# Rework of the setup phase: batched layer norm, score rows through one small matmul and a selector broadcast, fp16 split on GpSimd, deeper adjacency prefetch

A Trainium2 kernel in raw Bass, reviewed for correctness before it was run.

## The reference

~~~python
import numpy as np
import jax
import jax.numpy as jnp
def _softmax(x, axis=-1):
    return jax.nn.softmax(x, axis=axis)
def _gelu(x):
    return jax.nn.gelu(x, approximate=True)
def _silu(x):
    return jax.nn.silu(x)
def _sigmoid(x):
    return jax.nn.sigmoid(x)
def _layernorm(x, axis=-1, eps=1e-05):
    m = jnp.mean(x, axis=axis, keepdims=True)
    v = jnp.var(x, axis=axis, keepdims=True)
    return (x - m) / jnp.sqrt(v + eps)
def _scatter_add(tgt, idx, src, axis=0):
    return tgt.at[idx].add(src)
def _segment_sum(src, seg, n):
    return jax.ops.segment_sum(src, seg, n)
kernel_name = 'mk_adj_preln_d1_adj_r2_7c0a4e'
def setup_inputs(seed: int=0):
    np.random.seed(seed)
    _w = jnp.asarray
    def _rec_inputs():
        import jax
        import jax.numpy as jnp
        _gk = jax.random.key(seed)
        x = -0.0002928 + 1 * jax.random.normal(jax.random.fold_in(_gk, 1), (2048, 256), jnp.float32)
        _a = jax.random.bernoulli(jax.random.fold_in(_gk, 2), 0.00195312, (2048, 2048))
        _a = jnp.logical_or(_a, jnp.eye(2048, dtype=bool))
        _af = _a.astype(jnp.float32)
        _af = _af * jax.random.uniform(jax.random.fold_in(_gk, 3), (2048, 2048), jnp.float32, 0.05, 1000000000.0)
        adj = _af
        return (x, adj)
    x, adj = _rec_inputs()
    def _L0_gnn_setup():
        import jax, jax.numpy as jnp
        import numpy as np
        N_HEADS = 4
        N_HIDDEN = 256
        SLOPE = 0.01
        NEG = -1000000000.0
        key = jax.random.key(seed)
        k1, k2, k3, k4 = jax.random.split(key, 4)
        N, F_IN = (4096, 256)
        h = jax.random.normal(k1, (N, F_IN), dtype=jnp.float32)
        W = jax.random.normal(k2, (F_IN, N_HIDDEN * N_HEADS), dtype=jnp.float32) * 0.05
        a = jax.random.normal(k3, (N_HEADS, 2 * N_HIDDEN, 1), dtype=jnp.float32) * 0.05
        adj_mat = jnp.where(jax.random.uniform(k4, (N, N)) < 0.01, 0.0, NEG).astype(jnp.float32)
        return {'h': h, 'adj_mat': adj_mat, 'W': W, 'a': a}
    _L0_gnn_all = _L0_gnn_setup()
    _L0_gnn_in = {k: v for k, v in _L0_gnn_all.items() if k in ('W', 'a')}
    del _L0_gnn_all
    return {'x': x, 'adj': adj, 'L0_gnn_W': _L0_gnn_in['W'], 'L0_gnn_a': _L0_gnn_in['a']}
def reference(x, adj, L0_gnn_W, L0_gnn_a):
    import jax
    import jax.numpy as jnp
    def _L0_gnn_ref(h, adj_mat, W, a):
        import jax, jax.numpy as jnp
        import numpy as np
        N_HEADS = 4
        N_HIDDEN = 256
        SLOPE = 0.01
        NEG = -1000000000.0
        N = h.shape[0]
        ht = (h @ W).reshape(N, N_HEADS, N_HIDDEN).transpose(1, 0, 2)
        a_src = a[:, :N_HIDDEN, 0]
        a_dst = a[:, N_HIDDEN:, 0]
        src = jnp.einsum('hnd,hd->hn', ht, a_src)
        dst = jnp.einsum('hnd,hd->hn', ht, a_dst)
        e = jax.nn.leaky_relu(src[:, :, None] + dst[:, None, :], SLOPE) + adj_mat[None]
        att = jax.nn.softmax(e, axis=-1)
        h_prime = jnp.einsum('hij,hjd->hid', att, ht)
        return h_prime.mean(axis=0)
    h = jnp.maximum(_layernorm(x, axis=-1), 0.0)
    x = x + _L0_gnn_ref(h, adj, L0_gnn_W, L0_gnn_a)
    return x
_drawn_inputs = setup_inputs
def setup_inputs(seed=0):
    import zlib
    import numpy as np
    out = dict(_drawn_inputs(seed))
    spreads = {}
    factors = {}
    for name, (base, spread) in spreads.items():
        noise = np.random.default_rng([zlib.crc32(name.encode()), seed]).standard_normal(out[name].shape)
        drawn = base * np.exp(spread * noise) if base else spread * noise
        out[name] = jnp.asarray(drawn.astype(out[name].dtype))
    for name, factor in factors.items():
        out[name] = (out[name] * factor).astype(out[name].dtype)
    return out
~~~

## The kernel before

This version passed the check below.

~~~python
from contextlib import ExitStack
import concourse.bass as bass
from concourse import mybir
ALU = mybir.AluOpType
ACT = mybir.ActivationFunctionType
F32 = mybir.dt.float32
F16 = mybir.dt.float16
P = 128
EPS = 1e-5
FLT_MAX = 3.4028235e38
SLOPE = 0.01
H_SCALE = 2.0 ** 11
W_SCALE = 2.0 ** 14
def gat_layer(nc, x, adj, W, a, out):
    N, F = x.shape
    HEADS, D2, _ = a.shape
    D = D2 // 2
    TILES = N // P
    KC = F // P
    HALF = TILES // 2
    GROUPS = 2 * HEADS
    NH = HEADS * TILES
    LB = 4
    BATCHES = TILES // LB
    DBLK = N // 2 // 512
    MM_PER_GROUP = KC * TILES // GROUPS
    assert HEADS == 4 and KC == 2 and D == F and N == 2048
    HI_ON_DVE = (3, 7)
    ctx = ExitStack()
    with ctx:
        def sb(name, shape, dt):
            return ctx.enter_context(nc.sbuf_tensor(name, shape, dt))
        def sem(name):
            return ctx.enter_context(nc.semaphore(name))
        dst_rows = sb("dst_rows", [P, HEADS, N], F32)
        h_hi = sb("h_hi", [P, TILES, F], F16)
        h_lo = sb("h_lo", [P, TILES, F], F16)
        w_sb = sb("w_sb", [P, KC, HEADS * D], F32)
        src_col = sb("src_col", [P, NH], F32)
        adj_sb = sb("adj_sb", [P, 2, N], F32)
        biased = sb("biased", [P, 2, N], F32)
        e = sb("e", [P, HEADS, N], F32)
        wt = sb("wt", [P, 2, 2, TILES, HEADS * P], F16)
        u_sb = sb("u_sb", [P, KC, HEADS * P], F32)
        neg_max = sb("neg_max", [P, HEADS], F32)
        row_sum = sb("row_sum", [P, 2, HEADS], F32)
        row_inv = sb("row_inv", [P, 2, HEADS], F32)
        x_res = sb("x_res", [P, 2, F], F32)
        o_sb = sb("o_sb", [P, 2, F], F32)
        ident = sb("ident", [P, P], F32)
        mean_var = sb("mean_var", [P, TILES, 2], F32)
        stats = sb("stats", [P, TILES, 6], F32)
        var_eps = sb("var_eps", [P, TILES], F32)
        std = sb("std", [P, TILES], F32)
        rstd = sb("rstd", [P, TILES], F32)
        newton = sb("newton", [P, TILES], F32)
        wa = sb("wa", [P, KC, 2, HEADS], F32)
        wa_rep = biased[:, 1, 0:KC * HEADS * P].rearrange("p (k h m) -> p k h m", k=KC, h=HEADS)
        x_sb = wt[:, 0, 0, :, :].rearrange("p c m -> p (c m)").bitcast(F32).rearrange("p (t f) -> p t f", t=TILES)
        h_sb = wt[:, 0, 1, :, :].rearrange("p c m -> p (c m)").bitcast(F32).rearrange("p (t f) -> p t f", t=TILES)
        a_sb = wt[:, 1, 0, 0:TILES // 2, :].rearrange("p c m -> p (c m)").bitcast(F32).rearrange(
            "p (h s d) -> p h s d", h=HEADS, s=2)
        prod = wt[:, 1, 1, :, :].bitcast(F32)
        hT = e[:, 2:4, :]
        tp = ctx.enter_context(nc.psum_tensor("tp", [P, 2, HALF * P], F32))
        u_ps = ctx.enter_context(nc.psum_tensor("u_ps", [P, KC, HEADS * P], F32))
        f_ps = ctx.enter_context(nc.psum_tensor("f_ps", [P, HEADS, D], F32))
        pair = [u_ps[:, :, :].rearrange("p k m -> p (k m)"), f_ps[:, :, :].rearrange("p h d -> p (h d)")]
        src_ps = tp[:, 0, 0:NH]
        x_batch_in = [sem(f"x_batch_in{k}") for k in range(BATCHES)]
        w_in = sem("w_in")
        a_in = sem("a_in")
        adj_in = [sem(f"adj_in{u}") for u in range(2)]
        x_res_in = [sem(f"x_res_in{u}") for u in range(2)]
        out_written = [sem(f"out_written{u}") for u in range(2)]
        ident_zero = sem("ident_zero")
        ident_ready = sem("ident_ready")
        ln_step = sem("ln_step")
        var_ready = sem("var_ready")
        std_ready = sem("std_ready")
        z_ready = sem("z_ready")
        h_ready = sem("h_ready")
        hT_in_psum = sem("hT_in_psum")
        hT_ready = sem("hT_ready")
        h_split = sem("h_split")
        wa_done = sem("wa_done")
        wa_ready = sem("wa_ready")
        src_in_psum = sem("src_in_psum")
        src_ready = sem("src_ready")
        dst_in_psum = sem("dst_in_psum")
        dst_ready = sem("dst_ready")
        relu_done = sem("relu_done")
        biased_done = sem("biased_done")
        max_done = sem("max_done")
        exp_done = sem("exp_done")
        transposed = sem("transposed")
        hi_by_act = sem("hi_by_act")
        hi_by_dve = sem("hi_by_dve")
        lo_done = sem("lo_done")
        u_done = sem("u_done")
        u_copied = sem("u_copied")
        final_done = sem("final_done")
        inv_step = sem("inv_step")
        inv_done = sem("inv_done")
        acc_step = sem("acc_step")
        acc_done = sem("acc_done")
        block = ctx.enter_context(nc.Block())
        def wait(eng, s, count):
            if not (isinstance(count, int) and count <= 0):
                eng.wait_ge(s, count)
        x_t = x.rearrange("(t p) f -> p t f", p=P)
        @block.sync
        def _(sp):
            for k in range(BATCHES):
                sp.dma_start(x_sb[:, LB * k:LB * (k + 1), :], x_t[:, LB * k:LB * (k + 1), :]).then_inc(
                    x_batch_in[k], 16)
            def load_tile(t, u):
                wait(sp, biased_done, HEADS * (t - 1))
                sp.dma_start(adj_sb[:, u, :], adj[bass.ts(t, P), :]).then_inc(adj_in[u], 16)
                wait(sp, acc_done, t - 1)
                sp.dma_start(x_res[:, u, :], x[bass.ts(t, P), :]).then_inc(x_res_in[u], 16)
            def store_tile(t, u):
                sp.wait_ge(acc_done, t + 1)
                sp.dma_start(out[bass.ts(t, P), :], o_sb[:, u, :]).then_inc(out_written[u], 16)
            load_tile(0, 0)
            load_tile(1, 1)
            with sp.Fori(1, TILES // 2) as p:
                for u in range(2):
                    sp.wait_ge(biased_done, HEADS * (2 * p + u - 1))
                    sp.dma_start(adj_sb[:, u, :], adj[bass.ts(2 * p + u, P), :]).then_inc(adj_in[u], 16)
                    sp.wait_ge(acc_done, 2 * p + u - 1)
                    sp.dma_start(out[bass.ts(2 * p + u - 2, P), :], o_sb[:, u, :]).then_inc(out_written[u], 16)
                    sp.dma_start(x_res[:, u, :], x[bass.ts(2 * p + u, P), :]).then_inc(x_res_in[u], 16)
            store_tile(TILES - 2, 0)
            store_tile(TILES - 1, 1)
            for u in range(2):
                sp.wait_ge(out_written[u], 16 * (TILES // 2))
        @block.gpsimd
        def _(pool):
            nc.gpsimd.memset(ident[:, :], 0.0).then_inc(ident_zero, 1)
            pool.wait_ge(ident_zero, 1)
            nc.gpsimd.affine_select(out=ident[:, :], in_=ident[:, :], compare_op=ALU.not_equal, fill=1.0,
                                    base=0, pattern=[[-1, P]], channel_multiplier=1).then_inc(ident_ready, 1)
            def add_bias(n, h, u, p):
                if h == 0:
                    pool.wait_ge(adj_in[u], 16 * (p + 1))
                wait(pool, max_done, n - 1)
                nc.gpsimd.tensor_tensor(biased[:, h % 2, :], adj_sb[:, u, :], dst_rows[:, h, :],
                                        ALU.add).then_inc(biased_done, 1)
            for n in range(2 * HEADS):
                if n < HEADS:
                    pool.wait_ge(dst_ready, 2 * n + 2)
                if n == 1:
                    pool.wait_ge(dst_ready, 2 * HEADS)
                add_bias(n, n % HEADS, n // HEADS, 0)
            with pool.Fori(1, TILES // 2) as p:
                for u in range(2):
                    for h in range(HEADS):
                        add_bias(HEADS * (2 * p + u) + h, h, u, p)
        @block.tensor
        def _(pe):
            def transpose_group(t, g):
                h, half = g // 2, g % 2
                pe.wait_ge(exp_done, HEADS * t + h + 1)
                wait(pe, lo_done, GROUPS * t + g - 1)
                for b in range(HALF):
                    c = HALF * half + b
                    last = pe.transpose(tp[:, g % 2, b * P:(b + 1) * P], e[:, h, c * P:(c + 1) * P], ident[:, :])
                last.then_inc(transposed, 1)
            def weighted_sum(t, u, g):
                f, quarter = g // (GROUPS // KC), g % (GROUPS // KC)
                if g == 0:
                    pe.wait_ge(lo_done, GROUPS * t + GROUPS - 1)
                if g == 2:
                    pe.wait_ge(lo_done, GROUPS * t + GROUPS)
                if quarter == 0:
                    wait(pe, u_copied, KC * (t - 1) + f + 1)
                for c in range(MM_PER_GROUP * quarter, MM_PER_GROUP * (quarter + 1)):
                    hi = h_hi[:, c, f * P:(f + 1) * P]
                    lo = h_lo[:, c, f * P:(f + 1) * P]
                    pe.matmul(u_ps[:, f, :], hi, wt[:, u, 0, c, :], start=(c == 0), stop=False)
                    pe.matmul(u_ps[:, f, :], hi, wt[:, u, 1, c, :], start=False, stop=False)
                    last = pe.matmul(u_ps[:, f, :], lo, wt[:, u, 0, c, :], start=False, stop=(c == TILES - 1))
                if quarter == GROUPS // KC - 1:
                    last.then_inc(u_done, 1)
            def final_products(t):
                pe.wait_ge(u_copied, KC * (t + 1))
                wait(pe, acc_done, t)
                for h in range(HEADS):
                    for k in range(KC):
                        last = pe.matmul(f_ps[:, h, :], u_sb[:, k, h * P:(h + 1) * P], w_sb[:, k, h * D:(h + 1) * D],
                                         start=(k == 0), stop=(k == KC - 1))
                last.then_inc(final_done, 1)
            def step(t, u, transposes=True, sums=True, finals=True):
                for g in range(GROUPS):
                    if transposes:
                        transpose_group(t, g)
                    if sums:
                        weighted_sum(t - 1, 1 - u, g)
                    if finals and g == 1:
                        final_products(t - 2)
            pe.wait_ge(ident_ready, 1)
            for k in range(BATCHES):
                pe.wait_ge(h_ready, k + 1)
                wait(pe, hT_ready, k - 1)
                for f in range(KC):
                    for b in range(LB):
                        at = (f * LB + b) * P
                        last = pe.transpose(pair[k % 2][:, at:at + P], h_sb[:, LB * k + b, f * P:(f + 1) * P],
                                            ident[:, :])
                last.then_inc(hT_in_psum, 1)
            pe.wait_ge(hT_ready, BATCHES)
            pe.wait_ge(wa_ready, 1)
            for t in range(TILES):
                for k in range(KC):
                    last = pe.matmul(src_ps[:, HEADS * t:HEADS * (t + 1)], hT[:, k, t * P:(t + 1) * P],
                                     wa[:, k, 0, :], start=(k == 0), stop=(k == KC - 1))
            last.then_inc(src_in_psum, 1)
            for r in range(2 * HEADS):
                h, half = r // 2, r % 2
                wait(pe, dst_ready, r - 1)
                for b in range(DBLK):
                    j = (half * DBLK + b) * 512
                    for k in range(KC):
                        last = pe.matmul(pair[r % 2][:, b * 512:(b + 1) * 512], wa_rep[:, k, h, :],
                                         hT[:, k, j:j + 512], start=(k == 0), stop=(k == KC - 1))
                last.then_inc(dst_in_psum, 1)
            pe.wait_ge(h_split, 1)
            pe.wait_ge(dst_ready, 2 * HEADS)
            step(0, 0, sums=False, finals=False)
            step(1, 1, finals=False)
            with pe.Fori(1, TILES // 2) as p:
                for u in range(2):
                    step(2 * p + u, u)
            step(TILES, 0, transposes=False)
            step(TILES + 1, 1, transposes=False, sums=False)
        @block.scalar
        def _(act):
            act.dma_start(w_sb[:, :, :], W.rearrange("(k p) n -> p k n", p=P)).then_inc(w_in, 16)
            act.dma_start(a_sb.rearrange("p h s d -> p (h s d)"), a.rearrange("h d o -> o (h d)").to_broadcast(
                [P, HEADS * 2 * D])).then_inc(a_in, 16)
            act.wait_ge(var_ready, 1)
            nc.scalar.activation(std[:, :], var_eps[:, :], ACT.Sqrt).then_inc(std_ready, 1)
            for k in range(BATCHES):
                act.wait_ge(z_ready, k + 1)
                nc.scalar.activation(h_sb[:, LB * k:LB * (k + 1), :], x_sb[:, LB * k:LB * (k + 1), :],
                                     ACT.Relu).then_inc(h_ready, 1)
                act.wait_ge(hT_in_psum, k + 1)
                nc.scalar.copy(hT[:, :, 512 * k:512 * (k + 1)],
                               pair[k % 2].rearrange("p (f j) -> p f j", f=KC)).then_inc(hT_ready, 1)
            def relu(n, h):
                if isinstance(n, int) and n < HEADS:
                    act.wait_ge(dst_ready, 2 * h + 2)
                    if n == 0:
                        act.wait_ge(src_ready, 1)
                    if n == 2:
                        act.wait_ge(dst_ready, 2 * HEADS)
                wait(act, transposed, 2 * (n - HEADS) + 2)
                nc.scalar.activation(e[:, h, :], dst_rows[:, h, :], ACT.Relu, bias=src_col[:, bass.ds(n, 1)],
                                     scale=(1 - SLOPE) / SLOPE).then_inc(relu_done, 1)
            def exp(n, h, u, t):
                act.wait_ge(max_done, n + 1)
                if h == 0:
                    wait(act, inv_done, t)
                nc.scalar.activation(e[:, h, :], e[:, h, :], ACT.Exp, bias=neg_max[:, h:h + 1], scale=-1.0,
                                     accum_out=row_sum[:, u, h:h + 1]).then_inc(exp_done, 1)
            def split_hi(t, u, g):
                h, half = g // 2, g % 2
                act.wait_ge(transposed, GROUPS * t + g + 1)
                if g == 0:
                    wait(act, u_done, KC * (t - 1))
                nc.scalar.activation(wt[:, u, 0, HALF * half:HALF * (half + 1), h * P:(h + 1) * P],
                                     tp[:, g % 2, :].rearrange("p (c i) -> p c i", c=HALF),
                                     ACT.Copy, scale=W_SCALE).then_inc(hi_by_act, 1)
            def copy_u(t, f):
                act.wait_ge(u_done, KC * t + f + 1)
                wait(act, final_done, t)
                nc.scalar.copy(u_sb[:, f, :], u_ps[:, f, :]).then_inc(u_copied, 1)
            def slot(t, u, h):
                if 2 * h not in HI_ON_DVE:
                    split_hi(t, u, 2 * h)
                static = isinstance(t, int)
                if h == 0 and not (static and t < 2):
                    copy_u(t - 2, 1)
                if h == 2 and not (static and t < 1):
                    copy_u(t - 1, 0)
                h1, h3 = (h + 1) % HEADS, (h + 3) % HEADS
                n = HEADS * t + h
                if not (static and n + 1 >= NH):
                    exp(n + 1, h1, u if h1 else 1 - u, t)
                if 2 * h + 1 not in HI_ON_DVE:
                    split_hi(t, u, 2 * h + 1)
                if not (static and n + 3 >= NH):
                    relu(n + 3, h3)
            relu(0, 0)
            relu(1, 1)
            exp(0, 0, 0, 0)
            relu(2, 2)
            for t in range(2):
                for h in range(HEADS):
                    slot(t, t, h)
            with act.Fori(1, TILES // 2 - 1) as p:
                for u in range(2):
                    for h in range(HEADS):
                        slot(2 * p + u, u, h)
            for t in range(TILES - 2, TILES):
                for h in range(HEADS):
                    slot(t, t % 2, h)
            copy_u(TILES - 2, 1)
            copy_u(TILES - 1, 0)
            copy_u(TILES - 1, 1)
        @block.vector
        def _(dve):
            steps = [0]
            def link(ins):
                steps[0] += 1
                ins.then_inc(ln_step, 1)
                dve.wait_ge(ln_step, steps[0])
            for k in range(BATCHES):
                dve.wait_ge(x_batch_in[k], 16)
                for t in range(LB * k, LB * (k + 1)):
                    last = nc.vector.bn_stats(stats[:, t, :], x_sb[:, t, :])
            link(last)
            for t in range(TILES):
                last = nc.vector.bn_aggr(mean_var[:, t, :], stats[:, t, :])
            link(last)
            nc.vector.tensor_scalar(var_eps[:, :], mean_var[:, :, 1], EPS, None, ALU.add).then_inc(var_ready, 1)
            dve.wait_ge(w_in, 16)
            dve.wait_ge(a_in, 16)
            for k in range(KC):
                for s in range(2):
                    for h in range(HEADS):
                        last = nc.vector.tensor_tensor_reduce(
                            prod[:, (2 * k + s) * HEADS + h, :], w_sb[:, k, h * D:(h + 1) * D], a_sb[:, h, s, :], 1.0, 0.0, ALU.mult, ALU.add,
                            wa[:, k, s, h:h + 1])
            last.then_inc(wa_done, 1)
            dve.wait_ge(std_ready, 1)
            link(nc.vector.reciprocal(rstd[:, :], std[:, :]))
            link(nc.vector.tensor_tensor(newton[:, :], rstd[:, :], rstd[:, :], ALU.mult))
            link(nc.vector.tensor_tensor(newton[:, :], newton[:, :], var_eps[:, :], ALU.mult))
            link(nc.vector.tensor_scalar(newton[:, :], newton[:, :], -0.5, 1.5, ALU.mult, ALU.add))
            link(nc.vector.tensor_tensor(rstd[:, :], rstd[:, :], newton[:, :], ALU.mult))
            for k in range(BATCHES):
                for t in range(LB * k, LB * (k + 1)):
                    last = nc.vector.tensor_scalar(x_sb[:, t, :], x_sb[:, t, :], mean_var[:, t, 0:1],
                                                   rstd[:, t:t + 1], ALU.subtract, ALU.mult)
                last.then_inc(z_ready, 1)
            dve.wait_ge(wa_done, 1)
            nc.vector.tensor_copy(wa_rep[:, :, :, :].rearrange("p k h m -> p (k h) m") if False else
                                  wa_rep[:, :, :, :],
                                  wa[:, :, 1, :].unsqueeze(3).to_broadcast([P, KC, HEADS, P])).then_inc(wa_ready, 1)
            def copy_dst(r):
                h, half = r // 2, r % 2
                dve.wait_ge(dst_in_psum, r + 1)
                nc.vector.tensor_scalar(dst_rows[:, h, half * (N // 2):(half + 1) * (N // 2)], pair[r % 2], SLOPE,
                                        None, ALU.mult).then_inc(dst_ready, 1)
            def wait_scores(n):
                dve.wait_ge(relu_done, n + 1)
                dve.wait_ge(biased_done, n + 1)
                wait(dve, exp_done, n - HEADS + 1)
            def scores(h):
                nc.vector.tensor_tensor_reduce(e[:, h, :], e[:, h, :], biased[:, h % 2, :], -1.0, FLT_MAX, ALU.add,
                                               ALU.min, neg_max[:, h:h + 1]).then_inc(max_done, 1)
            dve.wait_ge(src_in_psum, 1)
            nc.vector.tensor_scalar(src_col[:, :], src_ps, 1 - SLOPE, None, ALU.mult).then_inc(src_ready, 1)
            copy_dst(0)
            copy_dst(1)
            dve.wait_ge(h_ready, BATCHES)
            link(nc.vector.tensor_scalar(h_hi[:, :, :], h_sb[:, :, :], H_SCALE, None, ALU.mult))
            copy_dst(2)
            copy_dst(3)
            nc.vector.scalar_tensor_tensor(
                h_lo[:, :, :].rearrange("p t f -> p (t f)"), h_sb[:, :, :].rearrange("p t f -> p (t f)"), H_SCALE,
                h_hi[:, :, :].rearrange("p t f -> p (t f)"), ALU.mult, ALU.subtract).then_inc(h_split, 1)
            wait_scores(0)
            scores(0)
            copy_dst(4)
            copy_dst(5)
            copy_dst(6)
            copy_dst(7)
            wait_scores(1)
            scores(1)
            def act_his(g):
                return sum(1 for k in range(g + 1) if k not in HI_ON_DVE)
            def split(t, u, g):
                h, half = g // 2, g % 2
                hi = wt[:, u, 0, HALF * half:HALF * (half + 1), h * P:(h + 1) * P]
                lo = wt[:, u, 1, HALF * half:HALF * (half + 1), h * P:(h + 1) * P]
                group = tp[:, g % 2, :].rearrange("p (c i) -> p c i", c=HALF)
                if g == 0:
                    wait(dve, u_done, KC * (t - 1))
                if g in HI_ON_DVE:
                    dve.wait_ge(transposed, GROUPS * t + g + 1)
                    nc.vector.tensor_scalar(hi, group, W_SCALE, None, ALU.mult).then_inc(hi_by_dve, 1)
                    dve.wait_ge(hi_by_dve, len(HI_ON_DVE) * t + HI_ON_DVE.index(g) + 1)
                else:
                    dve.wait_ge(hi_by_act, act_his(GROUPS - 1) * t + act_his(g))
                nc.vector.scalar_tensor_tensor(lo, group, W_SCALE, hi, ALU.mult, ALU.subtract).then_inc(lo_done, 1)
            def invert_sums(t, u):
                dve.wait_ge(exp_done, HEADS * (t + 1))
                wait(dve, acc_done, t - 1)
                nc.vector.tensor_scalar(row_inv[:, u, :], row_sum[:, u, :], HEADS * H_SCALE * W_SCALE, None,
                                        ALU.mult).then_inc(inv_step, 1)
                dve.wait_ge(inv_step, t + 1)
                nc.vector.reciprocal(row_inv[:, u, :], row_inv[:, u, :]).then_inc(inv_done, 1)
            def output(t, u, p):
                dve.wait_ge(final_done, t + 1)
                dve.wait_ge(inv_done, t + 1)
                dve.wait_ge(x_res_in[u], 16 * (p + 1))
                wait(dve, out_written[u], 16 * p)
                for h in range(HEADS):
                    last = nc.vector.scalar_tensor_tensor(
                        o_sb[:, u, :], f_ps[:, h, :], row_inv[:, u, h:h + 1], x_res[:, u, :] if h == 0 else o_sb[:, u, :],
                        ALU.mult, ALU.add)
                    if h < HEADS - 1:
                        last.then_inc(acc_step, 1)
                        dve.wait_ge(acc_step, (HEADS - 1) * t + h + 1)
                last.then_inc(acc_done, 1)
            def slot(t, u, p, h):
                static = isinstance(t, int)
                n = HEADS * t + h
                more = not (static and n + 2 >= NH)
                h2 = (h + 2) % HEADS
                if more:
                    wait_scores(n + 2)
                split(t, u, 2 * h)
                if more:
                    scores(h2)
                split(t, u, 2 * h + 1)
                if h == 0 and not (static and t < 1):
                    invert_sums(t - 1, 1 - u)
                if h == 1 and not (static and t < 2):
                    output(t - 2, u, p - 1)
            for t in range(2):
                for h in range(HEADS):
                    slot(t, t, 0, h)
            with dve.Fori(1, TILES // 2 - 1) as p:
                for u in range(2):
                    for h in range(HEADS):
                        slot(2 * p + u, u, p, h)
            for t in range(TILES - 2, TILES):
                for h in range(HEADS):
                    slot(t, t % 2, t // 2, h)
            invert_sums(TILES - 1, 1)
            output(TILES - 2, 0, TILES // 2 - 1)
            output(TILES - 1, 1, TILES // 2 - 1)
_INS = ['x', 'adj', 'L0_gnn_W', 'L0_gnn_a']
def kernel(**inputs):
    import numpy as _np
    import concourse.bacc as _bacc
    from concourse import mybir as _mybir
    from concourse.bass_utils import run_bass_kernel_spmd as _run
    nc = _bacc.Bacc("TRN2", target_bir_lowering=False, num_devices=1)
    arrays, args = {}, []
    for name in _INS:
        arr = _np.ascontiguousarray(inputs[name])
        arrays[f"in_{name}_dram"] = arr
        args.append(nc.dram_tensor(f"in_{name}_dram", arr.shape, _mybir.dt.from_np(arr.dtype), kind="ExternalInput").ap())
    out = nc.dram_tensor("out_dram", inputs['x'].shape, _mybir.dt.float32, kind="ExternalOutput").ap()
    gat_layer(nc, *args, out)
    r = _run(nc, [arrays], core_ids=[0])
    return r.results[0]["out_dram"]
~~~

## The change

The setup before the tile loop is pipelined in four-tile batches, so statistics, normalisation, transposes and the hi/lo fp16 split overlap. Layer norm and ReLU become one ScalarE activation with per-partition scale and bias, and the fp16 scale 2^11 is folded into `rstd`. All eight src/dst score rows come from one [8, N] matmul. A one-hot selector then spreads the dst rows over the partitions, and small transposes give the src columns. The sync engine also loads adjacency tiles two ahead.

~~~diff
--- before.py
+++ after.py
@@ -53,10 +53,12 @@
         var_eps = sb("var_eps", [P, TILES], F32)
         std = sb("std", [P, TILES], F32)
         rstd = sb("rstd", [P, TILES], F32)
         newton = sb("newton", [P, TILES], F32)
-        wa = sb("wa", [P, KC, 2, HEADS], F32)
-        wa_rep = biased[:, 1, 0:KC * HEADS * P].rearrange("p (k h m) -> p k h m", k=KC, h=HEADS)
+        shift = sb("shift", [P, TILES], F32)
+        wa = sb("wa", [P, KC, 2 * HEADS], F32)
+        rows = sb("rows", [2 * HEADS, N], F32)
+        pick = sb("pick", [2 * HEADS, HEADS, P], F32)
         x_sb = wt[:, 0, 0, :, :].rearrange("p c m -> p (c m)").bitcast(F32).rearrange("p (t f) -> p t f", t=TILES)
         h_sb = wt[:, 0, 1, :, :].rearrange("p c m -> p (c m)").bitcast(F32).rearrange("p (t f) -> p t f", t=TILES)
         a_sb = wt[:, 1, 0, 0:TILES // 2, :].rearrange("p c m -> p (c m)").bitcast(F32).rearrange(
             "p (h s d) -> p h s d", h=HEADS, s=2)
@@ -65,9 +67,10 @@
         tp = ctx.enter_context(nc.psum_tensor("tp", [P, 2, HALF * P], F32))
         u_ps = ctx.enter_context(nc.psum_tensor("u_ps", [P, KC, HEADS * P], F32))
         f_ps = ctx.enter_context(nc.psum_tensor("f_ps", [P, HEADS, D], F32))
         pair = [u_ps[:, :, :].rearrange("p k m -> p (k m)"), f_ps[:, :, :].rearrange("p h d -> p (h d)")]
-        src_ps = tp[:, 0, 0:NH]
+        src_ps = tp[:, 0, 0:TILES * 2 * HEADS].rearrange("p (t c) -> p t c", t=TILES)
+        rows_ps = tp[:, :, :].rearrange("p a m -> p (a m)")[0:2 * HEADS, :]
         x_batch_in = [sem(f"x_batch_in{k}") for k in range(BATCHES)]
         w_in = sem("w_in")
         a_in = sem("a_in")
         adj_in = [sem(f"adj_in{u}") for u in range(2)]
@@ -77,15 +80,18 @@
         ident_ready = sem("ident_ready")
         ln_step = sem("ln_step")
         var_ready = sem("var_ready")
         std_ready = sem("std_ready")
-        z_ready = sem("z_ready")
+        norm_ready = sem("norm_ready")
         h_ready = sem("h_ready")
         hT_in_psum = sem("hT_in_psum")
         hT_ready = sem("hT_ready")
         h_split = sem("h_split")
-        wa_done = sem("wa_done")
+        h_hi_ready = sem("h_hi_ready")
         wa_ready = sem("wa_ready")
+        pick_ready = sem("pick_ready")
+        rows_in_psum = sem("rows_in_psum")
+        rows_ready = sem("rows_ready")
         src_in_psum = sem("src_in_psum")
         src_ready = sem("src_ready")
         dst_in_psum = sem("dst_in_psum")
         dst_ready = sem("dst_ready")
@@ -113,35 +119,51 @@
         def _(sp):
             for k in range(BATCHES):
                 sp.dma_start(x_sb[:, LB * k:LB * (k + 1), :], x_t[:, LB * k:LB * (k + 1), :]).then_inc(
                     x_batch_in[k], 16)
-            def load_tile(t, u):
+            sp.dma_start(a_sb.rearrange("p h s d -> p (h s d)"), a.rearrange("h d o -> o (h d)").to_broadcast(
+                [P, HEADS * 2 * D])).then_inc(a_in, 16)
+            def load_adj(t, u):
                 wait(sp, biased_done, HEADS * (t - 1))
                 sp.dma_start(adj_sb[:, u, :], adj[bass.ts(t, P), :]).then_inc(adj_in[u], 16)
-                wait(sp, acc_done, t - 1)
+            def load_x(t, u):
                 sp.dma_start(x_res[:, u, :], x[bass.ts(t, P), :]).then_inc(x_res_in[u], 16)
-            def store_tile(t, u):
+            def store(t, u):
                 sp.wait_ge(acc_done, t + 1)
                 sp.dma_start(out[bass.ts(t, P), :], o_sb[:, u, :]).then_inc(out_written[u], 16)
-            load_tile(0, 0)
-            load_tile(1, 1)
-            with sp.Fori(1, TILES // 2) as p:
+            for t in range(2):
+                load_adj(t, t)
+                load_x(t, t)
+            for t in range(2, 4):
+                load_adj(t, t % 2)
+            with sp.Fori(1, TILES // 2 - 1) as p:
                 for u in range(2):
-                    sp.wait_ge(biased_done, HEADS * (2 * p + u - 1))
-                    sp.dma_start(adj_sb[:, u, :], adj[bass.ts(2 * p + u, P), :]).then_inc(adj_in[u], 16)
-                    sp.wait_ge(acc_done, 2 * p + u - 1)
-                    sp.dma_start(out[bass.ts(2 * p + u - 2, P), :], o_sb[:, u, :]).then_inc(out_written[u], 16)
-                    sp.dma_start(x_res[:, u, :], x[bass.ts(2 * p + u, P), :]).then_inc(x_res_in[u], 16)
-            store_tile(TILES - 2, 0)
-            store_tile(TILES - 1, 1)
+                    store(2 * p + u - 2, u)
+                    load_x(2 * p + u, u)
+                    load_adj(2 * p + u + 2, u)
+            for t in range(TILES - 2, TILES):
+                store(t - 2, t % 2)
+                load_x(t, t % 2)
+            for t in range(TILES - 2, TILES):
+                store(t, t % 2)
             for u in range(2):
                 sp.wait_ge(out_written[u], 16 * (TILES // 2))
         @block.gpsimd
         def _(pool):
             nc.gpsimd.memset(ident[:, :], 0.0).then_inc(ident_zero, 1)
             pool.wait_ge(ident_zero, 1)
             nc.gpsimd.affine_select(out=ident[:, :], in_=ident[:, :], compare_op=ALU.not_equal, fill=1.0,
                                     base=0, pattern=[[-1, P]], channel_multiplier=1).then_inc(ident_ready, 1)
+            pool.wait_ge(ident_ready, 1)
+            nc.gpsimd.tensor_copy(pick[:, :, :], ident[0:2 * HEADS, HEADS:2 * HEADS].unsqueeze(2).to_broadcast(
+                [2 * HEADS, HEADS, P])).then_inc(pick_ready, 1)
+            for k in range(BATCHES):
+                batch = slice(LB * k, LB * (k + 1))
+                pool.wait_ge(h_ready, k + 1)
+                nc.gpsimd.tensor_copy(h_hi[:, batch, :], h_sb[:, batch, :]).then_inc(h_hi_ready, 1)
+                pool.wait_ge(h_hi_ready, k + 1)
+                nc.gpsimd.tensor_tensor(h_lo[:, batch, :], h_sb[:, batch, :], h_hi[:, batch, :],
+                                        ALU.subtract).then_inc(h_split, 1)
             def add_bias(n, h, u, p):
                 if h == 0:
                     pool.wait_ge(adj_in[u], 16 * (p + 1))
                 wait(pool, max_done, n - 1)
@@ -149,10 +171,8 @@
                                         ALU.add).then_inc(biased_done, 1)
             for n in range(2 * HEADS):
                 if n < HEADS:
                     pool.wait_ge(dst_ready, 2 * n + 2)
-                if n == 1:
-                    pool.wait_ge(dst_ready, 2 * HEADS)
                 add_bias(n, n % HEADS, n // HEADS, 0)
             with pool.Fori(1, TILES // 2) as p:
                 for u in range(2):
                     for h in range(HEADS):
@@ -208,25 +228,34 @@
                         at = (f * LB + b) * P
                         last = pe.transpose(pair[k % 2][:, at:at + P], h_sb[:, LB * k + b, f * P:(f + 1) * P],
                                             ident[:, :])
                 last.then_inc(hT_in_psum, 1)
-            pe.wait_ge(hT_ready, BATCHES)
             pe.wait_ge(wa_ready, 1)
-            for t in range(TILES):
-                for k in range(KC):
-                    last = pe.matmul(src_ps[:, HEADS * t:HEADS * (t + 1)], hT[:, k, t * P:(t + 1) * P],
-                                     wa[:, k, 0, :], start=(k == 0), stop=(k == KC - 1))
-            last.then_inc(src_in_psum, 1)
-            for r in range(2 * HEADS):
-                h, half = r // 2, r % 2
-                wait(pe, dst_ready, r - 1)
+            for k in range(BATCHES):
+                pe.wait_ge(hT_ready, k + 1)
+                for f in range(KC):
+                    last = pe.matmul(rows_ps[:, 512 * k:512 * (k + 1)], wa[:, f, :],
+                                     hT[:, f, 512 * k:512 * (k + 1)], start=(f == 0), stop=(f == KC - 1))
+                last.then_inc(rows_in_psum, 1)
+            def spread_dst(q):
+                h, half = q // 2, q % 2
+                wait(pe, dst_ready, q - 1)
                 for b in range(DBLK):
                     j = (half * DBLK + b) * 512
-                    for k in range(KC):
-                        last = pe.matmul(pair[r % 2][:, b * 512:(b + 1) * 512], wa_rep[:, k, h, :],
-                                         hT[:, k, j:j + 512], start=(k == 0), stop=(k == KC - 1))
+                    last = pe.matmul(pair[q % 2][:, b * 512:(b + 1) * 512], pick[:, h, :], rows[:, j:j + 512],
+                                     start=True, stop=True)
                 last.then_inc(dst_in_psum, 1)
-            pe.wait_ge(h_split, 1)
+            pe.wait_ge(pick_ready, 1)
+            pe.wait_ge(rows_ready, BATCHES // 2)
+            spread_dst(0)
+            pe.wait_ge(rows_ready, BATCHES)
+            spread_dst(1)
+            for t in range(TILES):
+                last = pe.transpose(src_ps[:, t, :], rows[:, t * P:(t + 1) * P], ident[0:2 * HEADS, 0:2 * HEADS])
+            last.then_inc(src_in_psum, 1)
+            for q in range(2, 2 * HEADS):
+                spread_dst(q)
+            pe.wait_ge(h_split, BATCHES)
             pe.wait_ge(dst_ready, 2 * HEADS)
             step(0, 0, sums=False, finals=False)
             step(1, 1, finals=False)
             with pe.Fori(1, TILES // 2) as p:
@@ -236,26 +265,38 @@
             step(TILES + 1, 1, transposes=False, sums=False)
         @block.scalar
         def _(act):
             act.dma_start(w_sb[:, :, :], W.rearrange("(k p) n -> p k n", p=P)).then_inc(w_in, 16)
-            act.dma_start(a_sb.rearrange("p h s d -> p (h s d)"), a.rearrange("h d o -> o (h d)").to_broadcast(
-                [P, HEADS * 2 * D])).then_inc(a_in, 16)
-            act.wait_ge(var_ready, 1)
-            nc.scalar.activation(std[:, :], var_eps[:, :], ACT.Sqrt).then_inc(std_ready, 1)
-            for k in range(BATCHES):
-                act.wait_ge(z_ready, k + 1)
-                nc.scalar.activation(h_sb[:, LB * k:LB * (k + 1), :], x_sb[:, LB * k:LB * (k + 1), :],
-                                     ACT.Relu).then_inc(h_ready, 1)
+            def root(k):
+                act.wait_ge(var_ready, k + 1)
+                nc.scalar.activation(std[:, LB * k:LB * (k + 1)], var_eps[:, LB * k:LB * (k + 1)],
+                                     ACT.Sqrt).then_inc(std_ready, 1)
+            def normalise(k):
+                act.wait_ge(norm_ready, k + 1)
+                for t in range(LB * k, LB * (k + 1)):
+                    last = nc.scalar.activation(h_sb[:, t, :], x_sb[:, t, :], ACT.Relu, bias=shift[:, t:t + 1],
+                                                scale=rstd[:, t:t + 1])
+                last.then_inc(h_ready, 1)
+            def copy_hT(k):
                 act.wait_ge(hT_in_psum, k + 1)
                 nc.scalar.copy(hT[:, :, 512 * k:512 * (k + 1)],
                                pair[k % 2].rearrange("p (f j) -> p f j", f=KC)).then_inc(hT_ready, 1)
+            root(0)
+            root(1)
+            for k in range(BATCHES):
+                normalise(k)
+                if k + 2 < BATCHES:
+                    root(k + 2)
+                if k >= 1:
+                    copy_hT(k - 1)
+            copy_hT(BATCHES - 1)
             def relu(n, h):
                 if isinstance(n, int) and n < HEADS:
                     act.wait_ge(dst_ready, 2 * h + 2)
                     if n == 0:
                         act.wait_ge(src_ready, 1)
                     if n == 2:
-                        act.wait_ge(dst_ready, 2 * HEADS)
+                        act.wait_ge(rows_ready, BATCHES)
                 wait(act, transposed, 2 * (n - HEADS) + 2)
                 nc.scalar.activation(e[:, h, :], dst_rows[:, h, :], ACT.Relu, bias=src_col[:, bass.ds(n, 1)],
                                      scale=(1 - SLOPE) / SLOPE).then_inc(relu_done, 1)
             def exp(n, h, u, t):
@@ -315,72 +356,70 @@
             def link(ins):
                 steps[0] += 1
                 ins.then_inc(ln_step, 1)
                 dve.wait_ge(ln_step, steps[0])
-            for k in range(BATCHES):
+            def statistics(k):
                 dve.wait_ge(x_batch_in[k], 16)
                 for t in range(LB * k, LB * (k + 1)):
                     last = nc.vector.bn_stats(stats[:, t, :], x_sb[:, t, :])
-            link(last)
-            for t in range(TILES):
-                last = nc.vector.bn_aggr(mean_var[:, t, :], stats[:, t, :])
-            link(last)
-            nc.vector.tensor_scalar(var_eps[:, :], mean_var[:, :, 1], EPS, None, ALU.add).then_inc(var_ready, 1)
+                link(last)
+                for t in range(LB * k, LB * (k + 1)):
+                    last = nc.vector.bn_aggr(mean_var[:, t, :], stats[:, t, :])
+                link(last)
+                nc.vector.tensor_scalar(var_eps[:, LB * k:LB * (k + 1)], mean_var[:, LB * k:LB * (k + 1), 1], EPS,
+                                        None, ALU.add).then_inc(var_ready, 1)
+            def scale_and_shift(k):
+                batch = slice(LB * k, LB * (k + 1))
+                dve.wait_ge(std_ready, k + 1)
+                link(nc.vector.reciprocal(rstd[:, batch], std[:, batch]))
+                link(nc.vector.tensor_tensor(newton[:, batch], rstd[:, batch], rstd[:, batch], ALU.mult))
+                link(nc.vector.tensor_tensor(newton[:, batch], newton[:, batch], var_eps[:, batch], ALU.mult))
+                link(nc.vector.tensor_scalar(newton[:, batch], newton[:, batch], -0.5 * H_SCALE, 1.5 * H_SCALE,
+                                             ALU.mult, ALU.add))
+                link(nc.vector.tensor_tensor(rstd[:, batch], rstd[:, batch], newton[:, batch], ALU.mult))
+                nc.vector.scalar_tensor_tensor(shift[:, batch], mean_var[:, batch, 0], -1.0, rstd[:, batch],
+                                               ALU.mult, ALU.mult).then_inc(norm_ready, 1)
+            statistics(0)
+            for k in range(BATCHES):
+                if k + 1 < BATCHES:
+                    statistics(k + 1)
+                scale_and_shift(k)
             dve.wait_ge(w_in, 16)
             dve.wait_ge(a_in, 16)
             for k in range(KC):
                 for s in range(2):
                     for h in range(HEADS):
+                        c = s * HEADS + h
                         last = nc.vector.tensor_tensor_reduce(
-                            prod[:, (2 * k + s) * HEADS + h, :], w_sb[:, k, h * D:(h + 1) * D], a_sb[:, h, s, :], 1.0, 0.0, ALU.mult, ALU.add,
-                            wa[:, k, s, h:h + 1])
-            last.then_inc(wa_done, 1)
-            dve.wait_ge(std_ready, 1)
-            link(nc.vector.reciprocal(rstd[:, :], std[:, :]))
-            link(nc.vector.tensor_tensor(newton[:, :], rstd[:, :], rstd[:, :], ALU.mult))
-            link(nc.vector.tensor_tensor(newton[:, :], newton[:, :], var_eps[:, :], ALU.mult))
-            link(nc.vector.tensor_scalar(newton[:, :], newton[:, :], -0.5, 1.5, ALU.mult, ALU.add))
-            link(nc.vector.tensor_tensor(rstd[:, :], rstd[:, :], newton[:, :], ALU.mult))
-            for k in range(BATCHES):
-                for t in range(LB * k, LB * (k + 1)):
-                    last = nc.vector.tensor_scalar(x_sb[:, t, :], x_sb[:, t, :], mean_var[:, t, 0:1],
-                                                   rstd[:, t:t + 1], ALU.subtract, ALU.mult)
-                last.then_inc(z_ready, 1)
-            dve.wait_ge(wa_done, 1)
-            nc.vector.tensor_copy(wa_rep[:, :, :, :].rearrange("p k h m -> p (k h) m") if False else
-                                  wa_rep[:, :, :, :],
-                                  wa[:, :, 1, :].unsqueeze(3).to_broadcast([P, KC, HEADS, P])).then_inc(wa_ready, 1)
+                            prod[:, k * 2 * HEADS + c, :], w_sb[:, k, h * D:(h + 1) * D], a_sb[:, h, s, :], 1.0, 0.0,
+                            ALU.mult, ALU.add, wa[:, k, c:c + 1])
+            last.then_inc(wa_ready, 1)
+            for k in range(BATCHES):
+                dve.wait_ge(rows_in_psum, k + 1)
+                nc.vector.tensor_copy(rows[:, 512 * k:512 * (k + 1)],
+                                      rows_ps[:, 512 * k:512 * (k + 1)]).then_inc(rows_ready, 1)
             def copy_dst(r):
                 h, half = r // 2, r % 2
                 dve.wait_ge(dst_in_psum, r + 1)
-                nc.vector.tensor_scalar(dst_rows[:, h, half * (N // 2):(half + 1) * (N // 2)], pair[r % 2], SLOPE,
+                nc.vector.tensor_scalar(dst_rows[:, h, half * (N // 2):(half + 1) * (N // 2)], pair[r % 2], SLOPE / H_SCALE,
                                         None, ALU.mult).then_inc(dst_ready, 1)
             def wait_scores(n):
                 dve.wait_ge(relu_done, n + 1)
                 dve.wait_ge(biased_done, n + 1)
                 wait(dve, exp_done, n - HEADS + 1)
             def scores(h):
                 nc.vector.tensor_tensor_reduce(e[:, h, :], e[:, h, :], biased[:, h % 2, :], -1.0, FLT_MAX, ALU.add,
                                                ALU.min, neg_max[:, h:h + 1]).then_inc(max_done, 1)
-            dve.wait_ge(src_in_psum, 1)
-            nc.vector.tensor_scalar(src_col[:, :], src_ps, 1 - SLOPE, None, ALU.mult).then_inc(src_ready, 1)
             copy_dst(0)
             copy_dst(1)
-            dve.wait_ge(h_ready, BATCHES)
-            link(nc.vector.tensor_scalar(h_hi[:, :, :], h_sb[:, :, :], H_SCALE, None, ALU.mult))
-            copy_dst(2)
-            copy_dst(3)
-            nc.vector.scalar_tensor_tensor(
-                h_lo[:, :, :].rearrange("p t f -> p (t f)"), h_sb[:, :, :].rearrange("p t f -> p (t f)"), H_SCALE,
-                h_hi[:, :, :].rearrange("p t f -> p (t f)"), ALU.mult, ALU.subtract).then_inc(h_split, 1)
-            wait_scores(0)
-            scores(0)
-            copy_dst(4)
-            copy_dst(5)
-            copy_dst(6)
-            copy_dst(7)
-            wait_scores(1)
-            scores(1)
+            dve.wait_ge(src_in_psum, 1)
+            nc.vector.tensor_scalar(src_col[:, :].rearrange("p (t h) -> p t h", t=TILES), src_ps[:, :, 0:HEADS],
+                                    (1 - SLOPE) / H_SCALE, None, ALU.mult).then_inc(src_ready, 1)
+            for q in range(2, 2 * HEADS):
+                copy_dst(q)
+                if q == 3 or q == 5:
+                    wait_scores((q - 3) // 2)
+                    scores((q - 3) // 2)
             def act_his(g):
                 return sum(1 for k in range(g + 1) if k not in HI_ON_DVE)
             def split(t, u, g):
                 h, half = g // 2, g % 2
~~~

## The check

The check is the build for the chip, then a run in the instruction-level simulator with its race detector on. The run must end, and the outputs must be finite and agree with the reference within bounds. The ways it can end:

A. it passes
B. a data race: two accesses to the same memory (SBUF, PSUM or DRAM) that nothing orders, a PSUM bank conflict among them
C. a semaphore race: a wait that different increments can meet, or an increment or clear that is not ordered with a wait and can change what the wait sees
D. deadlock or hang: instructions wait on each other for ever, whether the build finds the cycle, the simulator stops, or the run times out
E. NaN or inf turns up in an output or on the way
F. wrong values: finite, but they differ from the reference by more than the check allows
G. a read of memory that was never written or still holds another tile's data, or an access out of bounds
H. the build refuses the kernel: no space, an operand or instruction that the hardware rules do not allow, or a check of the builder such as low-precision accumulation
I. the chip stops the program with an error

## The review, before the run

**Aliased `hT` (`e[:, 2:4, :]`).** The only readers left are the rows matmuls. `relu(2, 2)` is the first overwrite and waits `rows_ready >= BATCHES`, which DVE reaches only after `rows_in_psum` 4. `relu(3, 3)` follows on ScalarE. Safe.

While PE reads block k, ScalarE may still be writing `hT[:, :, 512 * k:...]` for a later k. The bytes are disjoint, but the two strided ranges interleave. Only a detector working on bounding ranges would object. This is the place that deserves the least trust.

**Aliased `h_sb`, `x_sb`, `a_sb`, `prod` (`wt`).**
- GpSimd now reads `h_sb`. PE waits `h_split >= BATCHES` before the first `transpose_group`, and every write to `wt` waits on `transposed`. All four GpSimd batches are therefore finished first.
- DVE's reads of `x_sb` are ordered through `var_ready` and `norm_ready`.
- `a_sb` and `prod` are dead once `wa_ready` fires, long before tile 1.
- `wa_rep` no longer lies in `biased[:, 1]`, so dropping the `n == 1` wait is right.

**PSUM.** `tp` + `u_ps` + `f_ps` is 4 + 2 + 2 banks.
- Each rows matmul fills one bank of `tp` (512 fp32), and DVE copies bank k while PE writes k+1.
- The src transposes reuse bank 0 after `rows_ready` 4.
- `step(0)` reuses it after `dst_ready` 8, and DVE issues the `src_ps` read before `copy_dst(2)`.
- `spread_dst(0)` writes `u_ps` after `hT_ready` 4. Later q wait `dst_ready >= q - 1`, which is the copy of q-2.
- Sixteen transposes starting in one bank accumulate nothing, so the cleared bits are harmless. The Trainium skill's PSUM page says a start clears bits, not data.

**Setup order.**
- ScalarE runs root 0, root 1, norm 0, root 2, norm 1, root 3, copy 0, norm 2, copy 1, norm 3, copy 2, copy 3.
- DVE runs stats 0, stats 1, scale 0, stats 2, scale 1, stats 3, scale 2, scale 3.
- Each wait (`var_ready`, `std_ready`, `norm_ready`) is met by an earlier entry on the other side.
- PE batch 2 needs `hT_ready` 1, and copy 0 precedes norm 2. Batch 3 needs 2, and copy 1 precedes norm 3.
- `scores(0)` needs `dst_ready` 2 and the src columns. `scores(1)` needs `dst_ready` 4, available when q = 5. There is no cycle.

**Sync engine.**
- Adjacency loads are 0–3 before the loop and 4–15 in p = 1..6, eight per slot.
- Reloading `adj_sb[u]` with t+2 waits `biased_done >= 4(t+1)`, so tile t has been consumed.
- Stores are 0–11 in the loop, then 12–13, then 14–15. That is eight per slot, matching `16 * (TILES // 2)`.
- `load_x(t)` follows `store(t-2)`, whose wait `acc_done >= t-1` frees `x_res[u]`.
- DVE slot (t, 2) needs adj t+1. That was issued in trip t-1 behind output t-3, which finished in slot (t-1, 1). No deadlock, and one DMA at a time per semaphore.

**GpSimd.** `pick[c, h, m] = ident[c, 4+h]` selects row 4+h, which is the dst row since `c = s * HEADS + h`. `h_lo` waits on `h_hi_ready`. All operands are SBUF.

**Shapes.**
- `wa[:, f, :]` is [128, 8] against `hT` [128, 512], giving [8, 512].
- The transpose [8, 128] with an 8×8 identity gives [128, 8].
- `src_ps[:, :, 0:HEADS]` matches `src_col` in (t h) order.
- `rows` and `pick` are fully written, so no NaN is read.

**SBUF space.** The sum is about 208,600 bytes per partition, against roughly 212,992 usable by the skill's SBUF page. It fits with about 4 KiB left.

**Numerics.**
- `newton` carries `H_SCALE` once, and `shift = -mean * rstd` inherits it.
- `copy_dst` and `src_col` divide it back out. `row_inv` still divides by `HEADS * H_SCALE * W_SCALE`.
- A normalised value is at most about 16, so 16 · 2048 = 32,768 is below the fp16 maximum.
- Scale and bias as [P, 1] pointers are legal for an activation.

Chances: A 84%, B 6%, C 1%, D 2%, E 1%, F 2%, G 1%, H 3%, I 0%.

Forecast: A

## The result

The version passed the check.

## Why

The version passed, and the kernel before also passed. No run is shown with one of the new waits removed, so each slip below was not run.

**`hT` inside `e[:, 2:4, :]`.** PE now reads `hT` block by block behind `pe.wait_ge(hT_ready, k + 1)`, where the old code waited for all four batches. ScalarE may be writing a later block meanwhile. The two touch different bytes, although the strided spans interleave, and no fault was reported. Waiting on `hT_ready` k would let the matmuls read blocks 2 and 3 before their copies; blocks 0 and 1 are already covered by PE's wait on `hT_ready` 2 before the last batch of transposes.

The first overwrite is `relu(2, 2)`. It waits `dst_ready` 2 · 2 + 2 = 6 and then `rows_ready` 4. The last `rows` copy needs `rows_in_psum` 4, so every matmul that reads `hT` has finished. The sixth dst copy stands after the four `rows` copies on DVE, so by counting the first wait already implies the second. Whether the detector needs the second wait is not shown.

**Dropped wait in GpSimd.** The old `wa_rep` lay in `biased[:, 1]`, which is why `n == 1` waited for all dst copies. The new `wa`, `rows` and `pick` are tensors of their own. Dropping the wait while keeping the alias would let `add_bias` overwrite weights that PE still had to read.

**`h_sb` inside `wt`.** GpSimd now does the fp16 split. `pe.wait_ge(h_split, BATCHES)` stands before `step(0, 0, ...)`, and each split into `wt` waits on `transposed`. The writes that land on `h_sb` are DVE's `lo` writes into `wt[:, 0, 1]`. The old `pe.wait_ge(h_split, 1)` would count batch 0 alone. By counting, `dst_ready` 8 also stands behind the splits: `copy_dst(7)` follows `scores(0)`, which needs `biased_done` 1, and GpSimd issues that add after all four batches. Whether the detector would accept that order alone is not shown.

**PSUM `tp`.** Rows block k fills one bank of 512 fp32, so DVE reads bank k while PE writes the next. The src transposes return to bank 0 behind `rows_ready` 4. `step(0)` returns behind `dst_ready` 8, and DVE's read of `src_ps` stands before `copy_dst(2)`. `spread_dst(0)` reads columns 0 to 1023, which are blocks 0 and 1, so `BATCHES // 2` is the right count.

**Adjacency prefetch.** `load_adj(T, u)` waits `biased_done` 4(T−1), so the last four adds on that slot, those of tile T−2, are done. In the Sync loop, with t = 2p+u, it stands behind `store(t-2)`, which needs output t−2 from DVE slot (t, 1). Tile t+2 is first needed later, in slot (t+1, 2). Placed behind `store(t)`, it would hang: output t stands in slot (t+2, 1), after slot (t+1, 2), which would wait for that very load.

**Scale.** `newton` multiplies `rstd` by 2^11 once and `shift` inherits it. For 256 features a normalised value is at most √255 ≈ 15.97, or about 32,700 scaled, below fp16's limit of 65,504. `row_inv` removes the factor in the output. Applying `H_SCALE` again in the split would overflow fp16.

**Not settled.** `adj` holds values up to 1e9, so each softmax row is nearly one-hot on its largest entry. By estimate, the scores are of order one, against gaps between the two largest entries that are typically near 1e8. Leaving out the division by `H_SCALE` in `copy_dst` or `src_col`, or selecting the wrong row in `pick`, would then probably not move the output past a bound. That part rests on reading: `ident[0:2 * HEADS, HEADS:2 * HEADS]` selects rows 4 to 7, and `c = s * HEADS + h` puts the dst rows there.

## On a chip

The pass does not show how closely a chip's fp32 matmuls reproduce the simulator's, nor whether the setup phase gets faster; nothing shown settles either. The Trainium skill's SBUF page says a DVE instruction with two SBUF inputs contends with a GpSimd instruction that reads SBUF, so moving the split to GpSimd may cost time on a chip without changing results.

## The review in hindsight

The forecast was right. Two steps decided it. The first followed each alias to its last reader: `hT` to the rows matmuls, `h_sb` to GpSimd's fourth batch, and `wa_rep` out of `biased`. The second placed `load_adj` against the DVE slot that first needs the tile.

The place it trusted least, interleaved strided ranges in `hT`, was rightly given only a small chance: the bytes are disjoint, and the run reported no race.

One real gap is in the numerics. The review checked that `copy_dst` and `src_col` divide `H_SCALE` out again, and that reading is correct. It did not look at the size of `adj` in the input setup, which suggests that the output would hardly reveal a modest finite error in the src and dst rows. The F chance should therefore have rested on the value path (`h_hi`, `h_lo`, `row_inv`) far more than on the score path.

## What to carry to other kernels

When a setup phase is cut into batches, list every buffer that aliases later storage, find its new last reader and engine, and check that the first overwriting instruction is ordered, directly or through another engine, behind the last batch's count, as PE's wait on `h_split` arranges here. When a wait is dropped, name the sharing that made it necessary and check that the sharing is gone. For a prefetch queued behind a store on one engine, place the output that the store needs before the first use of the prefetched tile on the consuming engine. Before taking a pass as proof of an arithmetic path, look at the inputs to see whether that path can move the result.
